# A change to a kernel

A Trainium2 kernel in raw Bass. Each change is traced through the code before it is run; then its result is given, and at the end why.

## The inputs

From the reference program:

~~~python
kernel_name = 'mk_gnn_resnorm_d4_gnn_r32_0bece4'
~~~

The reference program's inputs, by name, type and shape:

~~~text
x: float32 [50000, 96]
src: int32 [50000]
dst: int32 [50000]
edge_attr_96: float32 [50000, 96]
edge_weight: float32 [50000]
L0_gnn_W1: float32 [96, 96]
L0_gnn_W1_loop: float32 [96, 96]
L0_gnn_b1: float32 [96]
L0_gnn_W2: float32 [96, 96]
L0_gnn_W2_loop: float32 [96, 96]
L0_gnn_b2: float32 [96]
L1_gnn_Wq: float32 [96, 96]
L1_gnn_bq: float32 [96]
L1_gnn_Wk: float32 [96, 96]
L1_gnn_bk: float32 [96]
L1_gnn_We: float32 [96, 96]
L1_gnn_be: float32 [96]
L1_gnn_Wv: float32 [96, 96]
L1_gnn_bv: float32 [96]
L2_gnn_W1: float32 [96, 96]
L2_gnn_b1: float32 [96]
L2_gnn_W2: float32 [96, 96]
L2_gnn_b2: float32 [96]
~~~

## The kernel

This version passes the check below. Parts that the changes do not touch are left out, as marked.

~~~python
import math
from contextlib import ExitStack
import concourse.bass as bass
from concourse import mybir
F32 = mybir.dt.float32
I32 = mybir.dt.int32
BF16 = mybir.dt.bfloat16
ALU = mybir.AluOpType
ACT = mybir.ActivationFunctionType
AX = mybir.AxisListType
P = 128
T = 4
GR = P * T
EPS = 1e-5
FAR = 1 << 20
PAD = 1 << 16
SRC, DST, WEIGHT, END_DST, START_DST, SLOT, FIRST, INV_DEG, IS_END, HALF_INV = range(10)
NF = 10
DEPTH = 4
ENGINE_SIGNALS = {
    "A": dict(weighted=1, scanned=1, src_turned=1, own_turned=1, own_cols=1, conv_done=1, conv_out=1,
              x_turned=1, x_cols=1, loop1_done=1, h_rows=1, h_turned=1, h_cols=1, loop2_done=1, y1=2,
              ln1_dve=7, ln1_act=2, ln2_dve=7, ln2_act=3, ln3_dve=7, ln3_act=3,
              x2_turned=1, x2_cols=1, mlp1_done=1, mlp_hidden=1, mlp2_done=1, y2=1),
    "B": dict(ids_made=2, ln1_dve=7, ln1_act=3),
    "C": dict(weighted=1, scanned=1, src_turned=1, own_turned=1, own_cols=1, conv_done=1, y1=2,
              ln1_dve=8, ln1_act=3),
    "D": dict(src_turned=1, own_turned=1, edge_turned=1, src_cols=1, edge_cols=1, k_cols=1, filled=1,
              k_done=1, q_done=1, e_done=1, v_done=1, score=2, sum_done=1, exped=1, clipped=1,
              msg=1, scanned=1, z_scanned=1, z_guarded=1, z_inverse=1, attn=2, y_turned=1, ln1_dve=7,
              ln1_act=3),
    "E": dict(src_turned=1, own_turned=1, scanned=1, rst=1, mlp1_done=1, mlp_hidden=1, mlp2_done=1,
              y2=1, ln1_dve=7, ln1_act=3),
    "F": dict(src_turned=1, scanned=1, y_turned=1, conv_out=1),
    "G": dict(src_turned=1, scanned=1, y_turned=1, y1=1, y2=1, ln1_dve=7, ln1_act=3),
}
DMA_SIGNALS = {
    "A": dict(meta_in=2, x_in=1, ids_out=4, src_in=4, own_in=4, own_out=1, conv_stored=1, h_stored=1,
              x1_stored=1, x2_stored=1, x3_stored=1),
    "B": dict(meta_in=1, x_in=1, src_in=4, ids_stored=1, x1_stored=1),
    "C": dict(meta_in=3, x_in=2, src_in=4, x1_stored=1),
    "D": dict(meta_in=2, x_in=1, edge_in=1, src_in=4, x1_stored=1),
    "E": dict(meta_in=2, x_in=1, src_in=4, x1_stored=1),
    "F": dict(meta_in=3, src_in=4, x1_stored=1),
    "G": dict(meta_in=2, index_in=1, x_in=2, src_in=4, ids_out=4),
}
PHASES = "ABCDEFG"
class Step:
    def __init__(self, g, s, h, groups):
        self.g, self.s, self.h, self.groups = g, s, h, groups
        self.s2 = s % 2
    def back(self, n):
        if isinstance(self.g, int) and self.g < n:
            return None
        s = (self.s - n) % DEPTH
        return Step(self.g - n, s, self.h + (self.s - n - s) // DEPTH, self.groups)
    def ahead(self, n):
        if isinstance(self.g, int):
            n = min(n, self.groups - 1 - self.g)
        s = (self.s + n) % DEPTH
        return Step(self.g + n, s, self.h + (self.s + n - s) // DEPTH, self.groups)
class Signal:
    def __init__(self, sem, base, per):
        self.sem, self.base, self.per = sem, base, per
    def of(self, st, part=None):
        return self.sem, self.base + self.per * st.g + (self.per if part is None else part)
class DmaSignal:
    def __init__(self, sems, bases, per):
        self.sems, self.bases, self.per = sems, bases, per
    def of(self, st):
        return self.sems[st.s], self.bases[st.s] + 16 * self.per * (st.h + 1)
def ticks(eng, groups, delay, body):
    warm = -(-(delay + DEPTH) // DEPTH)
    def tick(n, u, j):
        def at(k):
            s = (u - k) % DEPTH
            g = n - k
            if isinstance(g, int) and not 0 <= g < groups:
                return None
            return Step(g, s, j + (u - k - s) // DEPTH, groups)
        body(at)
    for n in range(DEPTH * warm):
        tick(n, n % DEPTH, n // DEPTH)
    rounds = (groups - 1) // DEPTH
    assert rounds > warm
    with eng.Fori(warm, rounds) as j:
        for u in range(DEPTH):
            tick(DEPTH * j + u, u, j)
    for n in range(DEPTH * rounds, groups + delay):
        tick(n, n % DEPTH, n // DEPTH)
def gnn_kernel(nc, a, out):
    N, D = a["x"].shape
    E = a["src"].shape[0]
    NG = -(-E // GR)
    NG += NG % 2
    EP = NG * GR
    C = EP // P
    NLAST = N - (NG - 1) * GR
    HEADS = 8
    HD = D // HEADS
    CHUNKS = 32
    CH = EP // CHUNKS
    assert N == E and 0 < NLAST <= GR and NLAST % T == 0 and D < P
    def dram(name, shape, dt=F32):
        return nc.dram_tensor(name, shape, dt, kind="Internal").ap()
# ... lines 106 to 120 left out
    def groups(t):
        return t.rearrange("(g p t) d -> g p (t d)", p=P, t=T)
    nodes_in = a["x"][0:(NG - 1) * GR, :]
    nodes_out = out[0:(NG - 1) * GR, :]
    with ExitStack() as ctx:
        def sb(name, shape, dt=F32):
            return ctx.enter_context(nc.sbuf_tensor(name, shape, dt))
        def sem(name):
            return ctx.enter_context(nc.semaphore(name))
        deep_rows = [sb(f"deep_rows{i}", [P, DEPTH, T, D]) for i in range(3)]
        row_tiles = [sb(f"rows{i}", [P, 2, T, D]) for i in range(9)]
        deep_cols = sb("deep_cols", [D + 1, DEPTH, GR])
        col_tiles = [sb(f"cols{i}", [D + 1, 2, GR]) for i in range(8)]
        meta = sb("meta", [P, DEPTH, T, NF], I32)
        srcs = sb("srcs", [P, DEPTH, T, 4], I32)
        ids = sb("ids", [P, 2, T, 2], I32)
        flag = sb("flag", [D, DEPTH, GR], BF16)
        ln_tiles = [(sb(f"ln_st{i}", [P, 2, T, 6]), sb(f"ln_mv{i}", [P, 2, T, 2]), sb(f"ln_s{i}", [P, 2, 7, T]))
                    for i in range(3)]
        ident = sb("ident", [P, P])
        ones = sb("ones", [P, P])
        head_sum = sb("head_sum", [D, D])
        w = {n: sb(n, [D, D]) for n in ("L0_gnn_W1", "L0_gnn_W2")}
        for n in ("L0_gnn_W1_loop", "L0_gnn_W2_loop", "L1_gnn_Wq", "L1_gnn_Wk", "L1_gnn_We", "L1_gnn_Wv",
                  "L2_gnn_W1", "L2_gnn_W2"):
            w[n] = sb(n, [D + 1, D])
# ... lines 147 to 149 left out
        psum = [ctx.enter_context(nc.psum_tensor(f"bank{i}", [P, GR], F32)) for i in range(8)]
# ... lines 151 to 179 left out
        def signals(phase):
            found = {}
            earlier = PHASES[:PHASES.index(phase)]
            for n, per in ENGINE_SIGNALS[phase].items():
                found[n] = Signal(engine_sems[n], sum(ENGINE_SIGNALS[p].get(n, 0) for p in earlier) * NG, per)
            for n, per in DMA_SIGNALS[phase].items():
                dmas = sum(DMA_SIGNALS[p].get(n, 0) for p in earlier)
                found[n] = DmaSignal(dma_sems[n], [16 * dmas * c for c in in_slot], per)
            return found
# ... lines 189 to 211 left out
        def settle(eng):
            eng.sem_inc(s_settled, 1)
        def f32(tile):
            return tile.bitcast(F32)
        def word(st, f):
            return meta[:, st.s, :, f]
        def backwards(ap):
            (ps, pn), (fs, fn) = ap.ap
            return bass.AP(ap.tensor, ap.offset + fs * (fn - 1), [[ps, pn], [-fs, fn]])
        def lanes(tile):
            return tile.rearrange("d (p t) -> d p t", t=T)
        def rows_of(bank):
            return psum[bank][:, 0:T * D].rearrange("p (t d) -> p t d", t=T)
        def flat(tile):
            return tile.rearrange("p t d -> p (t d)")
        def turn(pe, bank, rows):
            for t in range(T):
                last = pe.transpose(lanes(psum[bank][0:D, :])[:, :, t], rows[:, t, :], ident[:, :])
            return last
        def turn_back(pe, bank, cols):
            for t in range(T):
                last = pe.transpose(rows_of(bank)[:, t, :], lanes(cols)[:, :, t], ident[0:D, 0:D])
            return last
        def times(pe, bank, *products):
            for t in range(T):
                for i, (cols, weight) in enumerate(products):
                    last = pe.matmul(rows_of(bank)[:, t, :], lanes(cols)[:, :, t], weight,
                                     start=(i == 0), stop=(i == len(products) - 1))
            return last
        def times_cols(pe, bank, cols, weight):
            return pe.matmul(psum[bank][0:D, :], weight, cols, start=True, stop=True)
        def ln_stats(dve, sg, n, st, y):
            stats, mv, sc = ln_tiles[n - 1]
            d, ac = sg[f"ln{n}_dve"], sg[f"ln{n}_act"]
            for t in range(T):
                last = dve.bn_stats(stats[:, st.s2, t, :], y[:, t, :])
            last.then_inc(d.sem, 1)
            dve.wait_ge(*d.of(st, 1))
            if ac.per == 3 and (old := st.back(2)):
                dve.wait_ge(*ac.of(old))
            settle(dve)
            for t in range(T):
                last = dve.bn_aggr(mv[:, st.s2, t, :], stats[:, st.s2, t, :])
            last.then_inc(d.sem, 1)
            dve.wait_ge(*d.of(st, 2))
            dve.tensor_scalar(sc[:, st.s2, 0, :], mv[:, st.s2, :, 1], EPS, None, ALU.add).then_inc(d.sem, 1)
        def ln_root(act, sg, n, st):
            _, _, sc = ln_tiles[n - 1]
            d, ac = sg[f"ln{n}_dve"], sg[f"ln{n}_act"]
            act.wait_ge(*d.of(st, 3))
            act.activation(sc[:, st.s2, 1, :], sc[:, st.s2, 0, :], ACT.Ln).then_inc(ac.sem, 1)
            act.wait_ge(*ac.of(st, 1))
            act.activation(sc[:, st.s2, 2, :], sc[:, st.s2, 1, :], ACT.Exp, scale=-0.5).then_inc(ac.sem, 1)
        def ln_scale(dve, sg, n, st, mask=None):
            _, mv, sc = ln_tiles[n - 1]
            d, ac = sg[f"ln{n}_dve"], sg[f"ln{n}_act"]
            v, r0, t1, t2 = (sc[:, st.s2, i, :] for i in (0, 2, 3, 4))
            r, nb = sc[:, st.s2, 5, :], sc[:, st.s2, 6, :]
            dve.wait_ge(*ac.of(st, 2))
            dve.tensor_tensor(t1, v, r0, ALU.mult).then_inc(d.sem, 1)
            dve.wait_ge(*d.of(st, 4))
            dve.scalar_tensor_tensor(t2, t1, -0.5, r0, ALU.mult, ALU.mult).then_inc(d.sem, 1)
            dve.wait_ge(*d.of(st, 5))
            dve.scalar_tensor_tensor(r, t2, 1.5, r0, ALU.add, ALU.mult).then_inc(d.sem, 1)
            dve.wait_ge(*d.of(st, 6))
            if mask is not None:
                dve.tensor_tensor(r, r, mask, ALU.mult).then_inc(d.sem, 1)
                dve.wait_ge(*d.of(st, 7))
            if ac.per == 3:
                dve.scalar_tensor_tensor(nb, mv[:, st.s2, :, 0], -1.0, r, ALU.mult, ALU.mult).then_inc(d.sem, 1)
        def ln_apply_dve(dve, sg, n, st, y, result):
            _, mv, sc = ln_tiles[n - 1]
            for t in range(T):
                last = dve.tensor_scalar(result[:, t, :], y[:, t, :], mv[:, st.s2, t, 0:1],
                                         sc[:, st.s2, 5, t:t + 1], ALU.subtract, ALU.mult)
            last.then_inc(sg[f"ln{n}_dve"].sem, 1)
        def ln_apply_act(act, sg, n, st, y, result):
            _, _, sc = ln_tiles[n - 1]
            act.wait_ge(*sg[f"ln{n}_dve"].of(st))
            for t in range(T):
                last = act.activation(result[:, t, :], y[:, t, :], ACT.Identity,
                                      bias=sc[:, st.s2, 6, t:t + 1], scale=sc[:, st.s2, 5, t:t + 1])
            last.then_inc(sg[f"ln{n}_act"].sem, 1)
        @block.sync
        def _(sp):
# ... lines 297 to 350 left out
            def free(*signals_of_old):
                for sig, old in signals_of_old:
                    if old:
                        sp.wait_ge(*sig.of(old))
                        settle(sp)
            def load_meta(st, sig, g):
                sp.dma_start(meta[:, st.s, :, :], meta_g[g]).then_inc(sig.sems[st.s], 16)
            def load_flags(st, sig, table, g):
                sp.dma_start(flag[:, st.s, :], table[bass.ds(g * GR, GR)].unsqueeze(0).to_broadcast([D, GR]))\
                    .then_inc(sig.sems[st.s], 16)
            def load_rows(st, sig, tile, table, g):
                sp.dma_start(flat(tile[:, st.s]), groups(table)[g]).then_inc(sig.sems[st.s], 16)
            def load_source(st, sig, g):
                sp.dma_start(srcs[:, st.s, :, :], source_g[g]).then_inc(sig.sems[st.s], 16)
            def finish(sg, *names):
                for n in names:
                    for s in range(DEPTH):
                        sp.wait_ge(sg[n].sems[s], sg[n].bases[s] + 16 * sg[n].per * in_slot[s])
                sp.sem_inc(s_phase, 1)
            sg = signals("A")
            xs, xd, x = deep_rows
            def phase_a(at):
                if st := at(0):
# ... lines 374 to 378 left out
                    if isinstance(st.g, int) and st.g == NG - 1:
                        sp.dma_start(flat(x[0:NLAST // T, st.s]),
                                     a["x"][(NG - 1) * GR:N, :].rearrange("(p t) d -> p (t d)", t=T))\
                            .then_inc(sg["x_in"].sems[st.s], 16)
                    else:
                        load_rows(st, sg["x_in"], x, nodes_in, st.g)
# ... lines 385 to 388 left out
            def phase_b(at):
                if st := at(0):
                    old = st.back(DEPTH)
                    free((sb_["src_in"], old))
                    load_meta(st, sb_["meta_in"], st.g)
                    free((sb_["ln1_act"], old))
                    load_rows(st, sb_["x_in"], x3, x3_t, NG + st.g)
            ticks(sp, NG, 0, phase_b)
            finish(sb_, "ids_stored", "x1_stored")
            sc = signals("C")
            hs, hown, x = deep_rows
            def phase_c(at):
                if st := at(0):
                    old = st.back(DEPTH)
                    free((sc["scanned"], old), (sc["src_in"], old), (sc["ln1_dve"], old))
                    load_source(st, sc["meta_in"], st.g)
                    load_meta(st, sc["meta_in"], st.g)
                    load_flags(st, sc["meta_in"], flags_f, st.g)
                    free((sc["own_turned"], old))
                    load_rows(st, sc["x_in"], hown, h_t, st.g)
                    load_rows(st, sc["x_in"], x, x_own, st.g)
            ticks(sp, NG, 0, phase_c)
            finish(sc, "x1_stored")
            sd = signals("D")
            xs, xo, ea = deep_rows
            def phase_d(at):
                if st := at(0):
                    g = NG - 1 - st.g
                    old = st.back(DEPTH)
                    free((sd["src_in"], old), (sd["scanned"], old))
                    load_source(st, sd["meta_in"], g)
                    load_flags(st, sd["meta_in"], flags_b, g)
                    free((sd["own_turned"], old))
                    load_rows(st, sd["x_in"], xo, x1_t, g)
                    free((sd["edge_turned"], old))
                    load_rows(st, sd["edge_in"], ea, edge_rows, g)
            ticks(sp, NG, 0, phase_d)
            finish(sd, "x1_stored")
            se = signals("E")
            xs, xo = deep_rows[:2]
            def phase_e(at):
                if st := at(0):
                    g = NG - 1 - st.g
                    old = st.back(DEPTH)
                    free((se["src_in"], old), (se["scanned"], old))
                    load_source(st, se["meta_in"], g)
                    load_flags(st, se["meta_in"], flags_b, g)
                    free((se["y2"], old))
                    load_rows(st, se["x_in"], xo, x2_t, g)
            ticks(sp, NG, 0, phase_e)
            finish(se, "x1_stored")
            sf = signals("F")
            def phase_f(at):
                if st := at(0):
                    g = NG - 1 - st.g
                    old = st.back(DEPTH)
                    free((sf["src_in"], old), (sf["scanned"], old), (sf["conv_out"], old))
                    load_source(st, sf["meta_in"], g)
                    load_flags(st, sf["meta_in"], flags_b, g)
                    load_meta(st, sf["meta_in"], g)
            ticks(sp, NG, 0, phase_f)
            finish(sf, "x1_stored")
            sh = signals("G")
            xs, xo, mo = deep_rows
            def phase_g(at):
                if st := at(0):
                    g = NG - 1 - st.g
                    old = st.back(DEPTH)
                    free((sh["src_in"], old), (sh["scanned"], old))
                    load_source(st, sh["meta_in"], g)
                    load_flags(st, sh["meta_in"], flags_b, g)
                    free((sh["y1"], old))
                    load_rows(st, sh["x_in"], xo, x3_t, g)
                    load_rows(st, sh["x_in"], mo, mean_t[0:EP, :], g)
                    free((sh["ids_out"], old))
                    load_meta(st, sh["index_in"], g)
            ticks(sp, NG, 0, phase_g)
            finish(sh, "ids_out")
        def gather(pool, tile, table, index, sig, st):
            pool.indirect_dma_start(out=tile, out_offset=None, in_=table,
                                    in_offset=bass.IndirectOffsetOnAxis(ap=index, axis=0),
                                    bounds_check=table.shape[0] - 1, oob_is_err=False).then_inc(sig.sems[st.s], 16)
        def scatter(pool, table, index, tile, sig, st):
            pool.indirect_dma_start(out=table, out_offset=bass.IndirectOffsetOnAxis(ap=index, axis=0), in_=tile,
                                    in_offset=None, bounds_check=N - 1, oob_is_err=False)\
                .then_inc(sig.sems[st.s], 16)
        @block.gpsimd
        def _(pool):
            pool.iota(slot_no[:, :], [[1, C]], base=0, channel_multiplier=C).then_inc(s_pool_const, 1)
            pool.iota(node_row[:, :, :], [[1, C], [0, 2]], base=EP, channel_multiplier=C).then_inc(s_pool_const, 1)
            pool.memset(ident[:, :], 0.0).then_inc(s_pool_const, 1)
            pool.memset(head_sum[:, :], float(HD) ** -0.5).then_inc(s_pool_const, 1)
            pool.wait_ge(s_pool_const, 4)
            pool.affine_select(out=ident[:, :], in_=ident[:, :], compare_op=ALU.not_equal, fill=1.0, base=0,
# ... lines 483 to 537 left out
            def phase_b(at):
                st = at(0)
                pool.wait_ge(*sb_["meta_in"].of(st))
                if old := st.back(2):
                    pool.wait_ge(*sb_["ids_made"].of(old))
                settle(pool)
                for t in range(T):
                    gather(pool, ids[:, st.s2, t, :], place, meta[:, st.s, t, SRC:SRC + 1], sb_["src_in"], st)
            ticks(pool, NG, 0, phase_b)
            def sources(phase, table, field, reader, extra=0, more=None):
                s = signals(phase)
                xs = deep_rows[0]
                pool.wait_ge(s_phase, PHASES.index(phase) + 1)
                def body(at):
                    if st := at(0):
                        pool.wait_ge(*s["meta_in"].of(st))
                        if old := st.back(DEPTH):
                            pool.wait_ge(*s[reader].of(old))
                        settle(pool)
                        for t in range(T):
                            gather(pool, xs[:, st.s, t, :], table, srcs[:, st.s, t, field:field + 1],
                                   s["src_in"], st)
                    if more:
                        more(s, at)
                ticks(pool, NG, extra, body)
            def attend(s, at):
                xs_c, ea_c, sc_c, ex_c, wv_c, z_c, rz_c, y_c = col_tiles
                if st := at(3):
                    pool.wait_ge(*s["z_inverse"].of(st))
                    pool.wait_ge(*s["scanned"].of(st))
                    if old := st.back(2):
                        pool.wait_ge(*s["y_turned"].of(old))
                    y = y_c[0:D, st.s2, :]
                    pool.tensor_tensor(y, wv_c[0:D, st.s2, :], rz_c[0:D, st.s2, :], ALU.mult)\
                        .then_inc(s["attn"].sem, 1)
                    pool.wait_ge(*s["attn"].of(st, 1))
                    pool.tensor_tensor(y, y, deep_cols[0:D, st.s, :], ALU.add).then_inc(s["attn"].sem, 1)
            def results(s, at):
                if st := at(3):
                    pool.wait_ge(*s["ln1_act"].of(st))
                    pool.wait_ge(*s["index_in"].of(st))
                    settle(pool)
                    for t in range(T):
                        scatter(pool, out, meta[:, st.s, t, START_DST:START_DST + 1], row_tiles[2][:, st.s2, t, :],
                                s["ids_out"], st)
# ... lines 583 to 588 left out
        def _(pe):
            pe.wait_ge(s_pads, 5)
            pe.wait_ge(s_prep, 5)
            pe.matmul(psum[0][:, 0:1], ones[:, :], small[:, 0:1], start=True, stop=True).then_inc(s_prep_pe, 1)
            pe.wait_ge(s_pool_const, 7)
            pe.wait_ge(s_prep, 16)
            pe.transpose(psum[1][0:1, 0:P], small[:, 2:3], ident[:, :]).then_inc(s_prep_pe, 1)
            pe.transpose(psum[2][0:1, 0:P], small[:, 3:4], ident[:, :]).then_inc(s_prep_pe, 1)
            pe.wait_ge(s_prep, 20)
            pe.matmul(psum[3][:, 0:1], row1[0:1, 2, :], ones[0:1, 0:1], start=True, stop=True).then_inc(s_prep_pe, 1)
# ... lines 599 to 660 left out
            def phase_c(at):
                if st := at(0):
                    pe.wait_ge(*sc["x_in"].of(st))
                    if old := st.back(2):
                        pe.wait_ge(*sc["own_cols"].of(old))
                    turn(pe, 2 + st.s2, hown[:, st.s]).then_inc(sc["own_turned"].sem, 1)
                    pe.wait_ge(*sc["weighted"].of(st))
                    if old := st.back(2):
                        pe.wait_ge(*sc["scanned"].of(old))
                    turn(pe, st.s2, xw[:, st.s2]).then_inc(sc["src_turned"].sem, 1)
                if st := at(1):
                    pe.wait_ge(*sc["scanned"].of(st))
                    pe.wait_ge(*sc["own_cols"].of(st))
                    if old := st.back(2):
                        pe.wait_ge(*sc["y1"].of(old))
                    times(pe, 4 + st.s2, (seg[0:D, st.s2], w["L0_gnn_W2"][:, :]),
                          (h_c[:, st.s2], w["L0_gnn_W2_loop"][:, :])).then_inc(sc["conv_done"].sem, 1)
            ticks(pe, NG, 1, phase_c)
            sd = signals("D")
            xs, xo, ea = deep_rows
            xs_c, ea_c, sc_c, ex_c, wv_c, z_c, rz_c, y_c = col_tiles
            xf_c = deep_cols
            pe.wait_ge(s_phase, 4)
            def phase_d(at):
                if st := at(4):
                    pe.wait_ge(*sd["attn"].of(st))
                    if old := st.back(1):
                        pe.wait_ge(*sd["ln1_act"].of(old))
                    turn_back(pe, 7, y_c[0:D, st.s2]).then_inc(sd["y_turned"].sem, 1)
                if st := at(0):
                    pe.wait_ge(*sd["x_in"].of(st))
                    if old := st.back(1):
                        pe.wait_ge(*sd["filled"].of(old))
                    turn(pe, 1, xo[:, st.s]).then_inc(sd["own_turned"].sem, 1)
                    pe.wait_ge(*sd["edge_in"].of(st))
                    if old := st.back(1):
                        pe.wait_ge(*sd["edge_cols"].of(old))
                    turn(pe, 2, ea[:, st.s]).then_inc(sd["edge_turned"].sem, 1)
                if st := at(2):
                    pe.wait_ge(*sd["score"].of(st))
                    times_cols(pe, 3, sc_c[0:D, st.s2], head_sum[:, :]).then_inc(sd["sum_done"].sem, 1)
                if st := at(1):
                    pe.wait_ge(*sd["filled"].of(st))
                    if old := st.back(1):
                        pe.wait_ge(*sd["score"].of(old))
                    times_cols(pe, 5, xf_c[:, st.s], w["L1_gnn_Wq"][:, :]).then_inc(sd["q_done"].sem, 1)
                    pe.wait_ge(*sd["edge_cols"].of(st))
                    times_cols(pe, 6, ea_c[:, st.s2], w["L1_gnn_We"][:, :]).then_inc(sd["e_done"].sem, 1)
                if st := at(0):
                    pe.wait_ge(*sd["src_in"].of(st))
                    if old := st.back(1):
                        pe.wait_ge(*sd["src_cols"].of(old))
                    turn(pe, 0, xs[:, st.s]).then_inc(sd["src_turned"].sem, 1)
                if st := at(1):
                    pe.wait_ge(*sd["src_cols"].of(st))
                    if old := st.back(1):
                        pe.wait_ge(*sd["exped"].of(old))
                    times_cols(pe, 3, xs_c[:, st.s2], w["L1_gnn_Wk"][:, :]).then_inc(sd["k_done"].sem, 1)
                    if old := st.back(1):
                        pe.wait_ge(*sd["msg"].of(old))
                    times_cols(pe, 4, xs_c[:, st.s2], w["L1_gnn_Wv"][:, :]).then_inc(sd["v_done"].sem, 1)
# ... lines 722 to 749 left out
                def phase_fg(at):
                    if st := at(0):
                        pe.wait_ge(*s["src_in"].of(st))
                        if old := st.back(2):
                            pe.wait_ge(*s["scanned"].of(old))
                        turn(pe, st.s2, xs[:, st.s]).then_inc(s["src_turned"].sem, 1)
                    if st := at(1):
                        pe.wait_ge(*s["scanned"].of(st))
                        if old := st.back(2):
                            pe.wait_ge(*s[reader].of(old))
                        turn_back(pe, 2 + st.s2, seg[0:D, st.s2]).then_inc(s["y_turned"].sem, 1)
                ticks(pe, NG, 1, phase_fg)
        @block.scalar
        def _(act):
            act.preload_act_table_set("natural_log_exp_and_others")
            def store(st, sig, made, tile, table, g):
                act.wait_ge(*made.of(st))
                act.dma_start(groups(table)[g], tile).then_inc(sig.sems[st.s], 16)
# ... lines 768 to 827 left out
                    act.activation(conv[:, st.s2], rows_of(2), ACT.Relu).then_inc(sg["conv_out"].sem, 1)
# ... lines 829 to 839 left out
            def phase_b(at):
# ... lines 841 to 844 left out
                                      flat(res[0:NLAST // T, st.s2])).then_inc(sb_["x1_stored"].sems[st.s], 16)
                    else:
                        act.dma_start(groups(nodes_out)[st.g], flat(res[:, st.s2]))\
                            .then_inc(sb_["x1_stored"].sems[st.s], 16)
# ... lines 849 to 851 left out
                if st := at(0):
                    ln_root(act, sb_, 1, st)
                    if old := st.back(2):
                        act.wait_ge(*sb_["x1_stored"].of(old))
                    ln_apply_act(act, sb_, 1, st, x3[:, st.s], res[:, st.s2])
            ticks(act, NG, 1, phase_b)
# ... lines 858 to 861 left out
            def phase_c(at):
                if st := at(3):
                    store(st, sc["x1_stored"], sc["ln1_act"], flat(x1[:, st.s2]), x1_t, st.g)
                if st := at(0):
                    act.wait_ge(*sc["own_turned"].of(st))
                    if old := st.back(2):
                        act.wait_ge(*sc["conv_done"].of(old))
                    act.activation(h_c[0:D, st.s2], psum[2 + st.s2][0:D, :], ACT.Copy)\
                        .then_inc(sc["own_cols"].sem, 1)
                if st := at(2):
                    ln_root(act, sc, 1, st)
                    if old := st.back(2):
                        act.wait_ge(*sc["x1_stored"].of(old))
                    ln_apply_act(act, sc, 1, st, y1[:, st.s2], x1[:, st.s2])
            ticks(act, NG, 3, phase_c)
            sd = signals("D")
            x2 = row_tiles[0]
            xs_c, ea_c, sc_c, ex_c, wv_c, z_c, rz_c, y_c = col_tiles
            act.wait_ge(s_phase, 4)
            def phase_d(at):
                if st := at(5):
                    store(st, sd["x1_stored"], sd["ln1_act"], flat(x2[:, st.s2]), x2_t, NG - 1 - st.g)
                if st := at(0):
                    act.wait_ge(*sd["edge_turned"].of(st))
                    if old := st.back(2):
                        act.wait_ge(*sd["e_done"].of(old))
                    act.activation(ea_c[0:D, st.s2], psum[2][0:D, :], ACT.Copy).then_inc(sd["edge_cols"].sem, 1)
                if st := at(2):
                    act.wait_ge(*sd["sum_done"].of(st))
                    if old := st.back(2):
                        act.wait_ge(*sd["z_scanned"].of(old))
                    act.activation(ex_c[0:D, st.s2], psum[3][0:D, :], ACT.Exp).then_inc(sd["exped"].sem, 1)
                if st := at(4):
                    ln_root(act, sd, 1, st)
                if st := at(0):
                    act.wait_ge(*sd["src_turned"].of(st))
                    if old := st.back(2):
                        act.wait_ge(*sd["v_done"].of(old))
                    act.activation(xs_c[0:D, st.s2], psum[0][0:D, :], ACT.Copy).then_inc(sd["src_cols"].sem, 1)
                if st := at(4):
                    if old := st.back(2):
                        act.wait_ge(*sd["x1_stored"].of(old))
                    ln_apply_act(act, sd, 1, st, rows_of(7), x2[:, st.s2])
                if st := at(1):
                    act.wait_ge(*sd["k_done"].of(st))
                    if old := st.back(2):
                        act.wait_ge(*sd["msg"].of(old))
                        act.wait_ge(*sd["z_scanned"].of(old))
                    act.activation(ex_c[0:D, st.s2], psum[3][0:D, :], ACT.Copy).then_inc(sd["k_cols"].sem, 1)
                if st := at(2):
                    act.wait_ge(*sd["z_scanned"].of(st))
                    if old := st.back(2):
                        act.wait_ge(*sd["attn"].of(old))
                    act.activation(rz_c[0:D, st.s2], z_c[0:D, st.s2], ACT.Copy, bias=1e-6)\
                        .then_inc(sd["z_guarded"].sem, 1)
            ticks(act, NG, 5, phase_d)
            se = signals("E")
            y2, x3 = row_tiles[:2]
            seg, rst, g_c = col_tiles[:3]
            act.wait_ge(s_phase, 5)
            def phase_e(at):
                if st := at(4):
                    store(st, se["x1_stored"], se["ln1_act"], flat(x3[:, st.s2]), x3_t, NG - 1 - st.g)
                if st := at(3):
                    ln_root(act, se, 1, st)
                    if old := st.back(2):
                        act.wait_ge(*se["x1_stored"].of(old))
                    ln_apply_act(act, se, 1, st, y2[:, st.s2], x3[:, st.s2])
                if st := at(1):
# ... lines 931 to 939 left out
            def phase_f(at):
                if st := at(2):
                    store(st, sf["x1_stored"], sf["conv_out"], flat(mean[:, st.s2]), mean_t[0:EP, :],
                          NG - 1 - st.g)
                if st := at(1):
                    act.wait_ge(*sf["y_turned"].of(st))
                    if old := st.back(2):
                        act.wait_ge(*sf["x1_stored"].of(old))
                    for t in range(T):
                        last = act.activation(mean[:, st.s2, t, :], rows_of(2 + st.s2)[:, t, :], ACT.Copy,
                                              scale=f32(meta[:, st.s, t, INV_DEG:INV_DEG + 1]))
                    last.then_inc(sf["conv_out"].sem, 1)
# ... lines 952 to 955 left out
            def phase_g(at):
                if st := at(2):
                    ln_root(act, sh, 1, st)
                    if old := st.back(2):
                        act.wait_ge(*sh["ids_out"].of(old))
                    ln_apply_act(act, sh, 1, st, y2[:, st.s2], res[:, st.s2])
            ticks(act, NG, 2, phase_g)
        @block.vector
        def _(dve):
# ... lines 965 to 975 left out
            def step(ins):
                done[0] += 1
                ins.then_inc(s_prep, 1)
                dve.wait_ge(s_prep, done[0])
# ... lines 980 to 1072 left out
            def weigh(s, st, rows, result):
                dve.wait_ge(*s["src_in"].of(st))
                if old := st.back(2):
                    dve.wait_ge(*s["src_turned"].of(old))
                weight = f32(meta[:, st.s, :, WEIGHT:WEIGHT + 1]).to_broadcast([P, T, D])
                dve.tensor_tensor(result[:, st.s2], rows[:, st.s], weight, ALU.mult).then_inc(s["weighted"].sem, 1)
            def scan(s, st, name, result, slot, data, backward, used=None):
                order = backwards if backward else (lambda ap: ap)
                carry = 0 if backward else GR - 1
                initial = 0.0
                if old := st.back(1):
                    dve.wait_ge(*s[name].of(old))
                    initial = result[0:D, slot(old), carry:carry + 1]
                if used:
                    dve.wait_ge(*used)
                dve.tensor_tensor_scan(order(result[0:D, slot(st), :]), order(flag[:, st.s, :]), order(data),
                                       initial=initial, op0=ALU.mult, op1=ALU.add).then_inc(s[name].sem, 1)
            def s2(st):
                return st.s2
            def mix(s, st, bank, own, tmp, y):
                q = s["y1"]
                dve.scalar_tensor_tensor(tmp[:, st.s2], rows_of(bank), 0.0, own[:, st.s], ALU.max, ALU.add)\
                    .then_inc(q.sem, 1)
                dve.wait_ge(*q.of(st, 1))
                dve.scalar_tensor_tensor(y[:, st.s2], tmp[:, st.s2], 0.5, own[:, st.s], ALU.mult, ALU.add)\
                    .then_inc(q.sem, 1)
                dve.wait_ge(*q.of(st))
# ... lines 1100 to 1140 left out
            def phase_b(at):
                st = at(0)
                q = sb_["ids_made"]
                dve.wait_ge(*sb_["x_in"].of(st))
                ln_stats(dve, sb_, 1, st, x3[:, st.s])
                dve.wait_ge(*sb_["src_in"].of(st))
                if old := st.back(DEPTH):
                    dve.wait_ge(*sb_["ids_stored"].of(old))
                dve.tensor_copy(srcs[:, st.s, :, 0:2], ids[:, st.s2, :, :]).then_inc(q.sem, 1)
                dve.tensor_scalar(srcs[:, st.s, :, 2:4], ids[:, st.s2, :, 1:2].to_broadcast([P, T, 2]),
                                  float(EP), None, ALU.min).then_inc(q.sem, 1)
                ln_scale(dve, sb_, 1, st)
# ... lines 1153 to 1157 left out
            def phase_c(at):
                if st := at(2):
                    dve.wait_ge(*sc["conv_done"].of(st))
                    if old := st.back(2):
                        dve.wait_ge(*sc["ln1_act"].of(old))
                    mix(sc, st, 4 + st.s2, x, tmp, y1)
                    ln_stats(dve, sc, 1, st, y1[:, st.s2])
                if st := at(0):
                    dve.wait_ge(*sc["meta_in"].of(st))
                    weigh(sc, st, hs, xw)
                if st := at(1):
                    dve.wait_ge(*sc["src_turned"].of(st))
                    old = st.back(2)
                    scan(sc, st, "scanned", seg, s2, psum[st.s2][0:D, :], False, old and sc["conv_done"].of(old))
                if st := at(2):
                    ln_scale(dve, sc, 1, st, f32(word(st, IS_END)))
            ticks(dve, NG, 2, phase_c)
            sd = signals("D")
            xs_c, ea_c, sc_c, ex_c, wv_c, z_c, rz_c, y_c = col_tiles
            xf_c = deep_cols
            dve.wait_ge(s_phase, 4)
            def phase_d(at):
                if st := at(2):
                    q = sd["score"]
                    dve.wait_ge(*sd["q_done"].of(st))
                    dve.wait_ge(*sd["k_cols"].of(st))
                    if old := st.back(2):
                        dve.wait_ge(*sd["msg"].of(old))
                    dve.tensor_tensor(sc_c[0:D, st.s2], ex_c[0:D, st.s2], psum[5][0:D, :], ALU.mult)\
                        .then_inc(q.sem, 1)
                    dve.wait_ge(*q.of(st, 1))
                    dve.wait_ge(*sd["e_done"].of(st))
                    dve.tensor_tensor(sc_c[0:D, st.s2], sc_c[0:D, st.s2], psum[6][0:D, :], ALU.mult)\
                        .then_inc(q.sem, 1)
                if st := at(0):
                    dve.wait_ge(*sd["meta_in"].of(st))
                    dve.wait_ge(*sd["own_turned"].of(st))
                    old = st.back(DEPTH)
                    if old:
                        dve.wait_ge(*sd["q_done"].of(old))
                    scan(sd, st, "filled", xf_c, lambda q: q.s, psum[1][0:D, :], True, old and sd["attn"].of(old))
                if st := at(4):
                    dve.wait_ge(*sd["y_turned"].of(st))
                    ln_stats(dve, sd, 1, st, rows_of(7))
                if st := at(2):
                    dve.wait_ge(*sd["exped"].of(st))
                    dve.tensor_scalar(ex_c[0:D, st.s2], ex_c[0:D, st.s2], math.exp(-5.0), math.exp(5.0), ALU.max,
                                      ALU.min).then_inc(sd["clipped"].sem, 1)
                    dve.wait_ge(*sd["clipped"].of(st))
                    old = st.back(2)
                    scan(sd, st, "z_scanned", z_c, s2, ex_c[0:D, st.s2], True, old and sd["z_guarded"].of(old))
                    dve.wait_ge(*sd["v_done"].of(st))
                    dve.wait_ge(*sd["sum_done"].of(st))
                    dve.tensor_tensor(sc_c[0:D, st.s2], psum[4][0:D, :], ex_c[0:D, st.s2], ALU.mult)\
                        .then_inc(sd["msg"].sem, 1)
                    dve.wait_ge(*sd["msg"].of(st))
                    scan(sd, st, "scanned", wv_c, s2, sc_c[0:D, st.s2], True, old and sd["attn"].of(old))
                if st := at(4):
                    ln_scale(dve, sd, 1, st)
                if st := at(2):
                    dve.wait_ge(*sd["z_guarded"].of(st))
                    dve.reciprocal(rz_c[0:D, st.s2], rz_c[0:D, st.s2]).then_inc(sd["z_inverse"].sem, 1)
            ticks(dve, NG, 4, phase_d)
            se = signals("E")
            xs, xo = deep_rows[:2]
            y2, x3 = row_tiles[:2]
            seg, rst, g_c = col_tiles[:3]
            dve.wait_ge(s_phase, 5)
            def phase_e(at):
                if st := at(3):
                    dve.wait_ge(*se["mlp2_done"].of(st))
                    if old := st.back(2):
                        dve.wait_ge(*se["ln1_act"].of(old))
                    dve.tensor_tensor(y2[:, st.s2], rows_of(6 + st.s2), xo[:, st.s], ALU.add)\
                        .then_inc(se["y2"].sem, 1)
                    dve.wait_ge(*se["y2"].of(st))
                    ln_stats(dve, se, 1, st, y2[:, st.s2])
                if st := at(1):
# ... lines 1236 to 1238 left out
                    scan(se, st, "scanned", seg, s2, psum[st.s2][0:D, :], True, old and se["rst"].of(old))
                    dve.wait_ge(*se["scanned"].of(st))
                    if old:
                        dve.wait_ge(*se["mlp1_done"].of(old))
# ... lines 1243 to 1249 left out
            def phase_f(at):
                st = at(0)
                dve.wait_ge(*sf["meta_in"].of(st))
                dve.wait_ge(*sf["src_turned"].of(st))
                old = st.back(2)
                scan(sf, st, "scanned", seg, s2, psum[st.s2][0:D, :], True, old and sf["y_turned"].of(old))
# ... lines 1256 to 1285 left out
PREP_ALL = 25
_INS = ["x", "src", "dst", "edge_attr_96", "edge_weight", "L0_gnn_W1", "L0_gnn_W1_loop", "L0_gnn_b1", "L0_gnn_W2",
        "L0_gnn_W2_loop", "L0_gnn_b2", "L1_gnn_Wq", "L1_gnn_bq", "L1_gnn_Wk", "L1_gnn_bk", "L1_gnn_We",
        "L1_gnn_be", "L1_gnn_Wv", "L1_gnn_bv", "L2_gnn_W1", "L2_gnn_b1", "L2_gnn_W2", "L2_gnn_b2"]
def kernel(**inputs):
# ... lines 1291 to 1296 left out
    for name in _INS:
        v = _np.ascontiguousarray(inputs[name])
        arrays[f"in_{name}_dram"] = v
        args[name] = nc.dram_tensor(f"in_{name}_dram", v.shape, _mybir.dt.from_np(v.dtype), kind="ExternalInput").ap()
    out = nc.dram_tensor("out_0_dram", inputs["x"].shape, _mybir.dt.float32, kind="ExternalOutput").ap()
# ... lines 1302 to 1305 left out
~~~

## The check

Each version is built for the chip and then run in the instruction-level simulator with its race detector on. The run must end, and the outputs must be finite and agree with the reference within bounds. A version can fail by a data race, a semaphore race, a deadlock, NaN or inf, wrong values, a read of memory that it has not written, or a refusal by the build. The simulator fills memory that was never written with NaN and refuses most reads of bytes that still belong to an earlier tile.

## Change 1, to the kernel above

~~~diff
--- before.py
+++ after.py
@@ -27,7 +27,7 @@
               ln1_dve=8, ln1_act=3),
     "D": dict(src_turned=1, own_turned=1, edge_turned=1, src_cols=1, edge_cols=1, k_cols=1, filled=1,
               k_done=1, q_done=1, e_done=1, v_done=1, score=2, sum_done=1, exped=1, clipped=1,
-              msg=1, scanned=1, z_scanned=1, z_guarded=1, z_inverse=1, attn=2, y_turned=1, ln1_dve=7,
+              msg=1, scanned=1, z_scanned=1, attn=2, y_turned=2, divided=3, ln1_dve=7,
               ln1_act=3),
     "E": dict(src_turned=1, own_turned=1, scanned=1, rst=1, mlp1_done=1, mlp_hidden=1, mlp2_done=1,
               y2=1, ln1_dve=7, ln1_act=3),
@@ -38,11 +38,11 @@
     "A": dict(meta_in=2, x_in=1, ids_out=4, src_in=4, own_in=4, own_out=1, conv_stored=1, h_stored=1,
               x1_stored=1, x2_stored=1, x3_stored=1),
     "B": dict(meta_in=1, x_in=1, src_in=4, ids_stored=1, x1_stored=1),
-    "C": dict(meta_in=3, x_in=2, src_in=4, x1_stored=1),
-    "D": dict(meta_in=2, x_in=1, edge_in=1, src_in=4, x1_stored=1),
-    "E": dict(meta_in=2, x_in=1, src_in=4, x1_stored=1),
-    "F": dict(meta_in=3, src_in=4, x1_stored=1),
-    "G": dict(meta_in=2, index_in=1, x_in=2, src_in=4, ids_out=4),
+    "C": dict(source_in=1, meta_in=2, x_in=2, src_in=4, x1_stored=1),
+    "D": dict(source_in=1, meta_in=1, x_in=1, edge_in=1, src_in=4, x1_stored=1),
+    "E": dict(source_in=1, meta_in=1, x_in=1, src_in=4, x1_stored=1),
+    "F": dict(source_in=1, meta_in=2, src_in=4, x1_stored=1),
+    "G": dict(source_in=1, meta_in=1, index_in=1, x_in=2, src_in=4, ids_out=4),
 }
 PHASES = "ABCDEFG"
 class Step:
@@ -137,6 +137,7 @@
         flag = sb("flag", [D, DEPTH, GR], BF16)
         ln_tiles = [(sb(f"ln_st{i}", [P, 2, T, 6]), sb(f"ln_mv{i}", [P, 2, T, 2]), sb(f"ln_s{i}", [P, 2, 7, T]))
                     for i in range(3)]
+        z_r = sb("z_rows", [P, 2, 2, T, HEADS])
         ident = sb("ident", [P, P])
         ones = sb("ones", [P, P])
         head_sum = sb("head_sum", [D, D])
@@ -222,6 +223,8 @@
             return tile.rearrange("d (p t) -> d p t", t=T)
         def rows_of(bank):
             return psum[bank][:, 0:T * D].rearrange("p (t d) -> p t d", t=T)
+        def head_rows(bank):
+            return psum[bank][:, T * D:T * D + T * HEADS].rearrange("p (t h) -> p t h", t=T)
         def flat(tile):
             return tile.rearrange("p t d -> p (t d)")
         def turn(pe, bank, rows):
@@ -400,8 +403,9 @@
             def phase_c(at):
                 if st := at(0):
                     old = st.back(DEPTH)
-                    free((sc["scanned"], old), (sc["src_in"], old), (sc["ln1_dve"], old))
-                    load_source(st, sc["meta_in"], st.g)
+                    free((sc["src_in"], old))
+                    load_source(st, sc["source_in"], st.g)
+                    free((sc["scanned"], old), (sc["ln1_dve"], old))
                     load_meta(st, sc["meta_in"], st.g)
                     load_flags(st, sc["meta_in"], flags_f, st.g)
                     free((sc["own_turned"], old))
@@ -415,8 +419,9 @@
                 if st := at(0):
                     g = NG - 1 - st.g
                     old = st.back(DEPTH)
-                    free((sd["src_in"], old), (sd["scanned"], old))
-                    load_source(st, sd["meta_in"], g)
+                    free((sd["src_in"], old))
+                    load_source(st, sd["source_in"], g)
+                    free((sd["scanned"], old))
                     load_flags(st, sd["meta_in"], flags_b, g)
                     free((sd["own_turned"], old))
                     load_rows(st, sd["x_in"], xo, x1_t, g)
@@ -430,8 +435,9 @@
                 if st := at(0):
                     g = NG - 1 - st.g
                     old = st.back(DEPTH)
-                    free((se["src_in"], old), (se["scanned"], old))
-                    load_source(st, se["meta_in"], g)
+                    free((se["src_in"], old))
+                    load_source(st, se["source_in"], g)
+                    free((se["scanned"], old))
                     load_flags(st, se["meta_in"], flags_b, g)
                     free((se["y2"], old))
                     load_rows(st, se["x_in"], xo, x2_t, g)
@@ -442,8 +448,9 @@
                 if st := at(0):
                     g = NG - 1 - st.g
                     old = st.back(DEPTH)
-                    free((sf["src_in"], old), (sf["scanned"], old), (sf["conv_out"], old))
-                    load_source(st, sf["meta_in"], g)
+                    free((sf["src_in"], old))
+                    load_source(st, sf["source_in"], g)
+                    free((sf["scanned"], old), (sf["conv_out"], old))
                     load_flags(st, sf["meta_in"], flags_b, g)
                     load_meta(st, sf["meta_in"], g)
             ticks(sp, NG, 0, phase_f)
@@ -454,8 +461,9 @@
                 if st := at(0):
                     g = NG - 1 - st.g
                     old = st.back(DEPTH)
-                    free((sh["src_in"], old), (sh["scanned"], old))
-                    load_source(st, sh["meta_in"], g)
+                    free((sh["src_in"], old))
+                    load_source(st, sh["source_in"], g)
+                    free((sh["scanned"], old))
                     load_flags(st, sh["meta_in"], flags_b, g)
                     free((sh["y1"], old))
                     load_rows(st, sh["x_in"], xo, x3_t, g)
@@ -550,7 +558,7 @@
                 pool.wait_ge(s_phase, PHASES.index(phase) + 1)
                 def body(at):
                     if st := at(0):
-                        pool.wait_ge(*s["meta_in"].of(st))
+                        pool.wait_ge(*s["source_in"].of(st))
                         if old := st.back(DEPTH):
                             pool.wait_ge(*s[reader].of(old))
                         settle(pool)
@@ -561,17 +569,17 @@
                         more(s, at)
                 ticks(pool, NG, extra, body)
             def attend(s, at):
-                xs_c, ea_c, sc_c, ex_c, wv_c, z_c, rz_c, y_c = col_tiles
+                xs_c, ea_c, sc_c, ex_c, wv_c, z_c, y_c = col_tiles[:7]
                 if st := at(3):
-                    pool.wait_ge(*s["z_inverse"].of(st))
-                    pool.wait_ge(*s["scanned"].of(st))
+                    pool.wait_ge(*s["z_scanned"].of(st))
                     if old := st.back(2):
                         pool.wait_ge(*s["y_turned"].of(old))
                     y = y_c[0:D, st.s2, :]
-                    pool.tensor_tensor(y, wv_c[0:D, st.s2, :], rz_c[0:D, st.s2, :], ALU.mult)\
+                    pool.scalar_tensor_tensor(y, z_c[0:D, st.s2, :], 1e-6, deep_cols[0:D, st.s, :], ALU.add, ALU.mult)\
                         .then_inc(s["attn"].sem, 1)
                     pool.wait_ge(*s["attn"].of(st, 1))
-                    pool.tensor_tensor(y, y, deep_cols[0:D, st.s, :], ALU.add).then_inc(s["attn"].sem, 1)
+                    pool.wait_ge(*s["scanned"].of(st))
+                    pool.tensor_tensor(y, y, wv_c[0:D, st.s2, :], ALU.add).then_inc(s["attn"].sem, 1)
             def results(s, at):
                 if st := at(3):
                     pool.wait_ge(*s["ln1_act"].of(st))
@@ -678,14 +686,19 @@
             ticks(pe, NG, 1, phase_c)
             sd = signals("D")
             xs, xo, ea = deep_rows
-            xs_c, ea_c, sc_c, ex_c, wv_c, z_c, rz_c, y_c = col_tiles
+            xs_c, ea_c, sc_c, ex_c, wv_c, z_c, y_c = col_tiles[:7]
             xf_c = deep_cols
             pe.wait_ge(s_phase, 4)
             def phase_d(at):
                 if st := at(4):
                     pe.wait_ge(*sd["attn"].of(st))
                     if old := st.back(1):
-                        pe.wait_ge(*sd["ln1_act"].of(old))
+                        pe.wait_ge(*sd["divided"].of(old))
+                    for t in range(T):
+                        last = pe.matmul(head_rows(7)[:, t, :], lanes(z_c[0:D, st.s2])[:, :, t],
+                                         ident[0:D, 0:D].rearrange("p (h c) -> p h c", c=HD)[:, :, 0],
+                                         start=True, stop=True)
+                    last.then_inc(sd["y_turned"].sem, 1)
                     turn_back(pe, 7, y_c[0:D, st.s2]).then_inc(sd["y_turned"].sem, 1)
                 if st := at(0):
                     pe.wait_ge(*sd["x_in"].of(st))
@@ -875,8 +888,8 @@
                     ln_apply_act(act, sc, 1, st, y1[:, st.s2], x1[:, st.s2])
             ticks(act, NG, 3, phase_c)
             sd = signals("D")
-            x2 = row_tiles[0]
-            xs_c, ea_c, sc_c, ex_c, wv_c, z_c, rz_c, y_c = col_tiles
+            x2, y_r = row_tiles[:2]
+            xs_c, ea_c, sc_c, ex_c, wv_c, z_c, y_c = col_tiles[:7]
             act.wait_ge(s_phase, 4)
             def phase_d(at):
                 if st := at(5):
@@ -901,19 +914,13 @@
                 if st := at(4):
                     if old := st.back(2):
                         act.wait_ge(*sd["x1_stored"].of(old))
-                    ln_apply_act(act, sd, 1, st, rows_of(7), x2[:, st.s2])
+                    ln_apply_act(act, sd, 1, st, y_r[:, st.s2], x2[:, st.s2])
                 if st := at(1):
                     act.wait_ge(*sd["k_done"].of(st))
                     if old := st.back(2):
                         act.wait_ge(*sd["msg"].of(old))
                         act.wait_ge(*sd["z_scanned"].of(old))
                     act.activation(ex_c[0:D, st.s2], psum[3][0:D, :], ACT.Copy).then_inc(sd["k_cols"].sem, 1)
-                if st := at(2):
-                    act.wait_ge(*sd["z_scanned"].of(st))
-                    if old := st.back(2):
-                        act.wait_ge(*sd["attn"].of(old))
-                    act.activation(rz_c[0:D, st.s2], z_c[0:D, st.s2], ACT.Copy, bias=1e-6)\
-                        .then_inc(sd["z_guarded"].sem, 1)
             ticks(act, NG, 5, phase_d)
             se = signals("E")
             y2, x3 = row_tiles[:2]
@@ -1173,8 +1180,9 @@
                     ln_scale(dve, sc, 1, st, f32(word(st, IS_END)))
             ticks(dve, NG, 2, phase_c)
             sd = signals("D")
-            xs_c, ea_c, sc_c, ex_c, wv_c, z_c, rz_c, y_c = col_tiles
+            xs_c, ea_c, sc_c, ex_c, wv_c, z_c, y_c = col_tiles[:7]
             xf_c = deep_cols
+            y_r = row_tiles[1]
             dve.wait_ge(s_phase, 4)
             def phase_d(at):
                 if st := at(2):
@@ -1197,15 +1205,28 @@
                         dve.wait_ge(*sd["q_done"].of(old))
                     scan(sd, st, "filled", xf_c, lambda q: q.s, psum[1][0:D, :], True, old and sd["attn"].of(old))
                 if st := at(4):
+                    q = sd["divided"]
+                    dve.wait_ge(*sd["y_turned"].of(st, 1))
+                    dve.tensor_scalar(z_r[:, st.s2, 0], head_rows(7), 1e-6, None, ALU.add).then_inc(q.sem, 1)
+                    dve.wait_ge(*q.of(st, 1))
+                    dve.reciprocal(z_r[:, st.s2, 1], z_r[:, st.s2, 0]).then_inc(q.sem, 1)
+                    dve.wait_ge(*q.of(st, 2))
                     dve.wait_ge(*sd["y_turned"].of(st))
-                    ln_stats(dve, sd, 1, st, rows_of(7))
+                    if old := st.back(2):
+                        dve.wait_ge(*sd["ln1_act"].of(old))
+                    dve.tensor_tensor(y_r[:, st.s2].rearrange("p t (h c) -> p (t h) c", c=HD),
+                                      psum[7][:, 0:T * D].rearrange("p (n c) -> p n c", c=HD),
+                                      z_r[:, st.s2, 1].rearrange("p t h -> p (t h)").unsqueeze(2)
+                                      .to_broadcast([P, T * HEADS, HD]), ALU.mult).then_inc(q.sem, 1)
+                    dve.wait_ge(*q.of(st))
+                    ln_stats(dve, sd, 1, st, y_r[:, st.s2])
                 if st := at(2):
                     dve.wait_ge(*sd["exped"].of(st))
                     dve.tensor_scalar(ex_c[0:D, st.s2], ex_c[0:D, st.s2], math.exp(-5.0), math.exp(5.0), ALU.max,
                                       ALU.min).then_inc(sd["clipped"].sem, 1)
                     dve.wait_ge(*sd["clipped"].of(st))
                     old = st.back(2)
-                    scan(sd, st, "z_scanned", z_c, s2, ex_c[0:D, st.s2], True, old and sd["z_guarded"].of(old))
+                    scan(sd, st, "z_scanned", z_c, s2, ex_c[0:D, st.s2], True, old and sd["y_turned"].of(old))
                     dve.wait_ge(*sd["v_done"].of(st))
                     dve.wait_ge(*sd["sum_done"].of(st))
                     dve.tensor_tensor(sc_c[0:D, st.s2], psum[4][0:D, :], ex_c[0:D, st.s2], ALU.mult)\
@@ -1214,9 +1235,6 @@
                     scan(sd, st, "scanned", wv_c, s2, sc_c[0:D, st.s2], True, old and sd["attn"].of(old))
                 if st := at(4):
                     ln_scale(dve, sd, 1, st)
-                if st := at(2):
-                    dve.wait_ge(*sd["z_guarded"].of(st))
-                    dve.reciprocal(rz_c[0:D, st.s2], rz_c[0:D, st.s2]).then_inc(sd["z_inverse"].sem, 1)
             ticks(dve, NG, 4, phase_d)
             se = signals("E")
             xs, xo = deep_rows[:2]
~~~

### Trace

1. Hunks in the diff's order.
- Signals, phase D: `z_guarded` and `z_inverse` go; `y_turned` 1 to 2; `divided=3` is new.
- DMA signals C to G: one load leaves `meta_in` (3 to 2, 2 to 1, 2 to 1, 3 to 2, 2 to 1) for `source_in=1`.
- New SBUF tile `z_rows` [128, 2, 2, 4, 8]; new helper `head_rows(bank)`, PSUM columns T*D onward.
- SP phases C to G: `load_source` moves ahead of the `scanned` wait and signals `source_in`.
- Pool `sources`: waits `source_in`. `attend`: y = (z + 1e-6) * xf, then + wv.
- PE phase D: four matmuls of `z_c` into `head_rows(7)`, then `turn_back` into bank 7, each with a `y_turned` increment; the wait is now on `divided`.
- ACT phase D: normalises from `y_r` = row_tiles[1]; the z guard is removed.
- DVE phase D: guard and reciprocal in row form, product into `y_r`, `ln_stats` on `y_r`; `z_scanned` reuse waits `y_turned`; the old reciprocal is removed.

2. Source loads. Could a `srcs` slot be overwritten under a gather? For g = 4, slot 0, SP runs `free((sd["src_in"], old))` with old g = 0. That is 4 gathers of 16, value base + 64, the full count, so all index reads for g = 0 are finished. Pool waits `source_in` at base + 16 for g = 0 and base + 32 for g = 4. The second load is issued only after `src_in` of g = 0, which Pool issues after its own wait, so the counts cannot mix.

3. Remaining `meta_in` users. Counts printed: C loads meta and flags (2), D flags (1), E flags (1), F flags and meta (2), G flags (1). All match the constants. DVE still waits in C (`sc["meta_in"].of(st)` before `weigh`), in D before the `filled` scan and in F before the scan. ACT in F reads `INV_DEG` after `y_turned`, which follows `scanned`, which follows DVE's wait. DVE's waits in E and G are in lines left out. Flags in slot s are rewritten after `scanned` of g-4, the last of the three scans in D, so the flag tile is held long enough.

4. Gather target. Pool keeps `pool.wait_ge(*s[reader].of(old))`, so `deep_rows[0]` does not rely on the `scanned` wait now moved after the source load. The reader names of each phase are among the lines left out.

5. Algebra and shapes. D = 96, HD = 12, T*D = 384, T*HEADS = 32, so `head_rows(7)` is columns 384 to 415 of 512: one bank. The stationary operand is `lanes(z_c)[:, :, t]`, [96, 128], and the moving one is identity columns 0, 12, ..., 84, [96, 8]. Output [p, h] = z[12h, p], the head's z. Then ((z + e) * xf + wv) / (z + e) = xf + wv / (z + e), the old formula. The product's output view merges t with stride 96 and h with stride 12: 96 = 8 * 12, a legal 32 by 12 pattern. Its input from bank 7 has the same shape, and only one tensor input is in PSUM.

6. Pool operands: `z_c`, `deep_cols`, `wv_c`, `y_c` are all SBUF. `scalar_tensor_tensor` on this engine is new; the Trainium skill does not say whether that form is refused there. `scanned` is awaited before `wv_c` is read; `z_scanned` before `z_c`. `deep_cols` is written by `filled`, which precedes this group's `q_done` and hence its `score` and z scan.

7. Reuse of `z_c`. The scan for g waits `y_turned.of(g-2)`, per = 2, so both PE batches are complete. Pool's read of `z_c` for g-2 precedes `attn`, which PE waited on. The carry read from g-1 is on DVE with `dve.wait_ge(*s[name].of(old))`. Covered.

8. Deadlock question. PE tick n waits `attn(n-4)` from Pool tick n-1 and `divided(n-5)` from DVE tick n-1. DVE tick n-1 needs `k_cols(n-3)`, `own_turned(n-1)`, `y_turned(n-5)` and `ln1_act(n-7)`, none of which comes from PE tick n. First trip, g = 0: no old waits; `y_turned` goes to base + 1, then base + 2. Last trip: the same chain drains. The removed ACT guard took its `attn` wait with it, but `rz_c` no longer exists. No cycle appears.

9. `y_r` and `z_r`. `y_r` slot s2 is rewritten after `ln1_act(g-2)`, full count 3, which follows ACT's reads. `z_r` is touched only by DVE, each step after a wait on `divided` 1, 2 or 3. Those bytes are written before read.

10. Bank 7 between groups. PE's first matmul for g waits `divided(g-1)` at 3, so both DVE reads of bank 7 for g-1 have finished. The next group is safe.

11. Bank 7 within a group. PE runs `last.then_inc(sd["y_turned"].sem, 1)` after the four z matmuls, then at once `turn_back(pe, 7, ...)`, with no wait between. DVE runs `dve.wait_ge(*sd["y_turned"].of(st, 1))`, for g = 0 base + 1, then `tensor_scalar(..., head_rows(7), 1e-6, ...)`. That value is reached while the four transposes into columns 0 to 383 are still to run. Does anything hold them back? The only PE waits are before the z matmuls, and DVE's `y_turned.of(st)` comes after its read. So DVE reads columns 384 to 415 while PE may write columns 0 to 383, on partitions 0 to 127 of the same bank. The Trainium skill's PSUM page says two engines on one bank and quadrant collide even at disjoint columns, and the rule is to guard by bank, not by address. The bytes differ, but the bank and all four quadrants are shared.

12. Does this happen on every trip? For g = 0, 1, any middle group and the last, the same pair is unordered, and the release of the DVE read coincides with the start of the transposes. Other bank handovers printed, such as bank 3 between `sum_done`, `exped` and `k_done`, hold PE back until the reader's semaphore.

13. Accumulation bits: each z matmul has `start=True, stop=True` and the transposes overwrite. Clearing bits leaves data alone, so the values in columns 384 to 415 survive. No wrong-value fault arises from that.

14. Weighing. The sums, counts and reuse waits hold. The one fault is the unordered same-bank pair of step 11, present from the first group of phase D. The forecast is a PSUM bank conflict reported as a race. Residual doubt: a checker that compares only bytes would let it through, and the Pool instruction form is unproven.

Verdict before the run: it fails with a data race (chance of passing: 15 in 100).

### Result

The version was refused by the build.

~~~text
ValueError: I-2412: Engine Pool is invalid for TensorScalarPtr instruction. Must be DVE. A scalar_tensor_tensor runs only on the Vector engine (DVE), and the compiler refuses the program. Use nc.vector.scalar_tensor_tensor
  line 83, in ticks: tick(n, n % DEPTH, n // DEPTH)
  line 81, in tick: body(at)
  line 569, in body: more(s, at)
  line 578, in attend: pool.scalar_tensor_tensor(y, z_c[0:D, st.s2, :], 1e-6, deep_cols[0:D, st.s, :], ALU.add, ALU.mult)\
~~~

## Trying a fix

The build refuses `pool.scalar_tensor_tensor` in `attend`: the form is a TensorScalarPtr instruction, legal only on DVE. Change 1 put it there in place of a plain `tensor_tensor`. A repair must compute (z + 1e-6) * xf on DVE and keep Pool's plain add. DVE may write `y_c` after the z scan, whose reuse wait is already `y_turned` of g-2. It needs its own counter: DVE at tick g+3 could raise a shared `attn` for g+1 before Pool adds for g. So `z_guarded=1` carries the product and `attn` falls to 1. No other printed Pool line uses the form. Step 11's bank 7 overlap would remain behind the refusal, so DVE's first read of `head_rows(7)` must wait for both `y_turned` increments.

~~~diff
--- before.py
+++ after.py
@@ -28,5 +28,5 @@
     "D": dict(src_turned=1, own_turned=1, edge_turned=1, src_cols=1, edge_cols=1, k_cols=1, filled=1,
               k_done=1, q_done=1, e_done=1, v_done=1, score=2, sum_done=1, exped=1, clipped=1,
-              msg=1, scanned=1, z_scanned=1, attn=2, y_turned=2, divided=3, ln1_dve=7,
+              msg=1, scanned=1, z_scanned=1, z_guarded=1, attn=1, y_turned=2, divided=3, ln1_dve=7,
               ln1_act=3),
     "E": dict(src_turned=1, own_turned=1, scanned=1, rst=1, mlp1_done=1, mlp_hidden=1, mlp2_done=1,
@@ -572,11 +572,8 @@
                 xs_c, ea_c, sc_c, ex_c, wv_c, z_c, y_c = col_tiles[:7]
                 if st := at(3):
-                    pool.wait_ge(*s["z_scanned"].of(st))
+                    pool.wait_ge(*s["z_guarded"].of(st))
                     if old := st.back(2):
                         pool.wait_ge(*s["y_turned"].of(old))
                     y = y_c[0:D, st.s2, :]
-                    pool.scalar_tensor_tensor(y, z_c[0:D, st.s2, :], 1e-6, deep_cols[0:D, st.s, :], ALU.add, ALU.mult)\
-                        .then_inc(s["attn"].sem, 1)
-                    pool.wait_ge(*s["attn"].of(st, 1))
                     pool.wait_ge(*s["scanned"].of(st))
                     pool.tensor_tensor(y, y, wv_c[0:D, st.s2, :], ALU.add).then_inc(s["attn"].sem, 1)
@@ -1207,5 +1204,5 @@
                 if st := at(4):
                     q = sd["divided"]
-                    dve.wait_ge(*sd["y_turned"].of(st, 1))
+                    dve.wait_ge(*sd["y_turned"].of(st))
                     dve.tensor_scalar(z_r[:, st.s2, 0], head_rows(7), 1e-6, None, ALU.add).then_inc(q.sem, 1)
                     dve.wait_ge(*q.of(st, 1))
@@ -1234,4 +1231,7 @@
                     dve.wait_ge(*sd["msg"].of(st))
                     scan(sd, st, "scanned", wv_c, s2, sc_c[0:D, st.s2], True, old and sd["attn"].of(old))
+                    dve.wait_ge(*sd["z_scanned"].of(st))
+                    dve.scalar_tensor_tensor(y_c[0:D, st.s2], z_c[0:D, st.s2], 1e-6, xf_c[0:D, st.s], ALU.add,
+                                             ALU.mult).then_inc(sd["z_guarded"].sem, 1)
                 if st := at(4):
                     ln_scale(dve, sd, 1, st)
~~~

DVE now runs the refused form, and Pool waits `z_guarded` and `scanned` before its add. `xf_c` is complete because `q_done` was awaited, and its slot is held through `z_guarded` and `attn`. The counts are one product and one add per group. No wait looks circular. Bank 7 is read only after the transposes. The new risks are the engine semaphores made in left-out lines and a view or semaphore-order fault that the early refusal hid; both look small. Chance of passing: 80 in 100.

The patched version passed the check.

The pass confirms that `scalar_tensor_tensor` builds on DVE and that the new counts close; the patched version was not run on a chip. The patch cures the refusal. It gives up Pool's product and the overlap of DVE's guard with the transposes into bank 7. The bank 7 wait was not tested alone. The product did not have to move to DVE, as the text before the run says it must: an ACT pass like the removed one, `ACT.Copy, bias=1e-6`, could make the guard, and Pool could then form the product with a plain `tensor_tensor`.

## Why change 1 failed

The message supplies the rule: this fused form belongs to DVE alone, whatever the operands, shapes or waits. Before the change, ACT's `bias=1e-6` pass made the guard and Pool ran only `tensor_tensor` in `attend`, so no Pool line there needed the fused form.

On a chip. The build refuses this version, so no program exists and nothing reaches a chip.

The trace in hindsight. Step 6 reached the deciding line. It noted that `scalar_tensor_tensor` "on this engine is new", and moved on after checking only that the operands are in SBUF and waited for. Step 14 then left it as "unproven" and ranked the race first, although a build refusal comes before any simulated access. Its sentence "The one fault is the unordered same-bank pair" was false, and so was the forecast of a data race: the Pool instruction was a fault too, and the one that ended the check. The printed code gave a hint: the other printed calls of this form are on `dve` (`mix`, `ln_scale`), and the printed Pool arithmetic in `attend` was `tensor_tensor` before the change. That is a hint and no rule.

The bank 7 overlap of step 11 was never run. Its order of events matches the printed lines, and the PSUM page calls such a pair a collision even at disjoint columns. The patched version does not have it: `y_turned` still counts two per group, but DVE waits for `y_turned.of(st)`, the full count, before reading `head_rows(7)`. Whether the checker would have reported the overlap stays open.

To carry over. When a change puts a new instruction form on Pool, as here with `scalar_tensor_tensor` in place of `tensor_tensor`, settle first whether that engine accepts the form. A refusal by the build is met before any race that the same change may hold.
